# Gated two-axis Toeplitz neural operator over eight 64×64 images

A Trainium2 kernel in raw Bass, and a series of changes to it. Each change is traced through the code, then its result is given.

The work is split into two halves of four images, each walked in 32 steps that are grouped as eight chunks of four. In the projection phase Pool scales `x` by its reciprocal norm, the tensor engine transposes it into PSUM bank 6, the scalar engine copies the high part to `xh`, the Vector engine writes the remainder to `xl`, and the tensor engine forms three products per weight before Silu fills `v` and a `u` tile that SP stores to DRAM. In `phase_c` the Vector engine builds Toeplitz matrices for 36 units of eight channels from staged coefficients, the tensor engine convolves along both axes, and the results are copied back into `v`. SP then reloads `u`, Pool gates it by `v`, and the gated tile is transposed, split and projected out, for the first half while the second half is being projected. Every engine runs its own queue, and counting semaphores are the only order between queues.

## The inputs

The reference program's inputs, by name, type and shape:

~~~text
x: float32 [8, 64, 64, 96]
L0_conv_u_w: float32 [288, 96]
L0_conv_u_b: float32 [288]
L0_conv_v_w: float32 [288, 96]
L0_conv_v_b: float32 [288]
L0_conv_o_w: float32 [96, 288]
L0_conv_o_b: float32 [96]
L0_conv_rpe1_pos_w: float32 [256, 1]
L0_conv_rpe1_pos_b: float32 [256]
L0_conv_rpe1_lw: float32 [3, 256, 256]
L0_conv_rpe1_lb: float32 [3, 256]
L0_conv_rpe1_out_w: float32 [288, 256]
L0_conv_rpe1_out_b: float32 [288]
L0_conv_rpe2_pos_w: float32 [256, 1]
L0_conv_rpe2_pos_b: float32 [256]
L0_conv_rpe2_lw: float32 [3, 256, 256]
L0_conv_rpe2_lb: float32 [3, 256]
L0_conv_rpe2_out_w: float32 [288, 256]
L0_conv_rpe2_out_b: float32 [288]
~~~

## The kernel

This version passes the check below. Parts that the changes do not touch are left out, as marked.

~~~python
import itertools
import concourse.bass as bass
from concourse import mybir
from contextlib import ExitStack
IMAGES, HEIGHT, WIDTH, E = 8, 64, 64, 96
D = 288
RPE, LAYERS = 256, 3
EPS = 1e-8
P = 128
H = P // 2
NB = 4
STEPS = HEIGHT // 2
HALVES = IMAGES // NB
ALL_STEPS = HALVES * STEPS
KE = E + 1
NCH = 3
KW = (P, P, D - 2 * P)
REST = 3 * KW[2]
UNIT = 8
UNITS = D // UNIT
RC = RPE // P
TOK = NB * P
CH = 4
CHUNKS = STEPS // CH
PAIRS = 4
STAGES = 3
EARLY = 256
ROOT_GUESS = 0x1FBD1DF5
def tno_kernel(nc, x, x_eT, u_wT, u_b, v_wT, v_b, o_wT, o_b, pos_w, pos_b, lwT, lb, out_wT, out_b, out):
    f32, f32r, i32 = mybir.dt.float32, mybir.dt.float32r, mybir.dt.int32
    ALU, ACT, AX = mybir.AluOpType, mybir.ActivationFunctionType, mybir.AxisListType
    ctx = ExitStack()
    with ctx:
        base = -(-nc.sbuf_base // 32) * 32
        def place(name, shape, offset, dtype=f32):
            return nc.alloc_sbuf_tensor_at(name, shape, dtype, offset=base + offset)
        V_BYTES = STEPS * D * NB * 4
        v = place("v", [P, D // 2, STEPS * NB, 2], 0)
        free_rows = place("free_rows", [P, D // 2, 2, P], 0)
        def rows(first, count, width=P, partitions=slice(0, P)):
            return free_rows[partitions, first:first + count, 1, 0:width]
        CHUNK_ROWS = CH * NB
        FREE_CHUNKS = CHUNKS // 2
        LW = FREE_CHUNKS * CHUNK_ROWS
        OW = LW + 2 * LAYERS * RC * RC
        OB = OW + 2 * RC * NCH
        RH = OB + 2 * NCH
        RSQ, RIN, W_RAW = RH + 2 * RC, RH + 4 * RC, RH + 6 * RC
        X_FREE = W_RAW + 2 * NCH
        assert X_FREE + CHUNK_ROWS <= D // 2
        def lw_row(n, o, layer, c):
            return LW + ((n * RC + o) * LAYERS + layer) * RC + c
        def by_network(first):
            return rows(first, 2 * RC).rearrange("p (n c) k -> p n c k", n=2)
        r_h, r_sq, r_in = by_network(RH), by_network(RSQ), by_network(RIN)
        V = V_BYTES
        U_BYTES = D * NB * 4
# ... lines 58 to 60 left out
        XHL = [22528, 32768]
# ... lines 62 to 68 left out
        def x_chunk(c):
            if c < FREE_CHUNKS:
                return rows(CHUNK_ROWS * c, CHUNK_ROWS, E)
            if c == FREE_CHUNKS:
                return free_rows[:, X_FREE:X_FREE + CHUNK_ROWS, 1, P - E:P]
            return x_late[c - FREE_CHUNKS - 1][:]
        x_n = place("x_n", [P, CH * NB, E], V + 22528)
        stage_place = [place(f"stage{k}", [P, 2, H, UNIT], V + U_BYTES * k) for k in range(CH)]
        STAGE_PLACES = ((0, 1, 3), (0, 1, 2))
# ... lines 78 to 90 left out
        K = V + 55552
# ... lines 92 to 100 left out
        def u_tile(half, r):
            return u_out if half or r % 2 else u_in[:, 2]
        ps = ctx.enter_context(nc.psum_tensor("ps", [P, 8, 512], f32))
        X_BANK, O_BANK, Y_BANK = 6, 7, 4
        VT_BANK = 4
        SET_BANK = [0, 2]
        A_SETS, R_BANK = 3, 7
        def pair_banks(half, t, pair):
            return 2 * ((PAIRS * t + pair) % A_SETS if half == 0 else pair % 2)
        u_dram = nc.dram_tensor("u_dram", (HALVES, STEPS, P, D * NB), f32, kind="Internal").ap()
        a_dram = nc.dram_tensor("a_dram", (2, UNITS, P, UNIT), f32, kind="Internal").ap()
        def sem(name):
            return ctx.enter_context(nc.semaphore(name))
# ... lines 114 to 124 left out
        xa_loaded = [sem(f"xa_loaded{k}") for k in range(2)]
        x_scaled, x_transposed, xh_ready, xl_ready = (
            sem("x_scaled"), sem("x_transposed"), sem("xh_ready"), sem("xl_ready"))
        projected, silu_done = sem("projected"), sem("silu_done")
        rows_set, g_rows_set = sem("rows_set"), sem("g_rows_set")
        ua_stored = [sem(f"ua_stored{k}") for k in range(2)]
        ub_stored = sem("ub_stored")
        u_loaded = [sem(f"u_loaded{k}") for k in range(CH)]
        ug_part, ug_ready, y_transposed = sem("ug_part"), sem("ug_ready"), sem("y_transposed")
        gh_ready, gl_ready = sem("gh_ready"), sem("gl_ready")
        o_projected, o_ready = sem("o_projected"), sem("o_ready")
        xe_loaded = [[sem(f"xe_loaded{h}{k}") for k in range((2, CH)[h])] for h in range(2)]
        o_stored = [[sem(f"o_stored{h}{k}") for k in range((2, CH)[h])] for h in range(2)]
        stage_loaded = [sem(f"stage_loaded{k}") for k in range(STAGES)]
        toepA_ready, toepB_ready = sem("toepA_ready"), sem("toepB_ready")
        vt_transposed, vt_ready = sem("vt_transposed"), sem("vt_ready")
        toep_zeroed = sem("toep_zeroed")
        columns_done, conv_done = sem("columns_done"), sem("conv_done")
        conv_out, conv_crossed = sem("conv_out"), sem("conv_crossed")
        FIRST = 2
        WARM = (12, 34, 8)
        A_UNITS = 4
        A_PARTS = UNITS // A_UNITS
        RPE_LOADS = 1 + 2 * (RC + RC + 1)
        def wait(engine, semaphore, count):
            if isinstance(count, int) and count <= 0:
                return
            engine.wait_ge(semaphore, count)
        def chunks(engine, body, alone=1, after=None, tail=2):
            for c in range(alone):
                body(c, c == 0, False)
            if after:
                after()
            with engine.Fori(alone, CHUNKS - tail) as c:
                body(c, False, False)
            for c in range(CHUNKS - tail, CHUNKS):
                body(c, False, c == CHUNKS - 1)
        Y_PARTS, TILES = 3, 4
        def conv_through(engine, half, unit):
            before = half * (Y_PARTS * (UNITS - 1) + 1)
            if unit < UNITS - 1:
                engine.wait_ge(conv_out, before + Y_PARTS * (unit + 1))
            else:
                engine.wait_ge(conv_out, before + Y_PARTS * unit + 1)
                engine.wait_ge(conv_crossed, 2 * (half + 1))
        block = ctx.enter_context(nc.Block())
        @block.sync
        def _(sp):
            def rows_of(half, step, steps, i):
                j, first = step // (STEPS // 2), STEPS * half + 2 * (step % (STEPS // 2))
                return x[first:first + 2 * steps].rearrange("s (q c) (j i e) -> j i c (s q) e", q=2, j=2, i=2)[j, i]
            def tokens_of(array, half, step):
                j, first = step // (STEPS // 2), STEPS * half + 2 * (step % (STEPS // 2))
                return array[first:first + 2].rearrange("s e (j m) -> j e s m", j=2)[j]
            def load_x_all(c):
                wait(sp, x_all_loaded, 32 * c)
                for i in range(2):
                    sp.dma_start(x_chunk(c)[H * i:H * i + H], rows_of(0, CH * c, CH, i)).then_inc(x_all_loaded, 16)
# ... lines 183 to 209 left out
            def store_a(part):
                sp.wait_ge(a_ready, 2)
                units = slice(A_UNITS * part, A_UNITS * (part + 1))
                for n in range(2):
                    sp.dma_start(a_dram[n, units].rearrange("u k c -> k u c"),
                                 r_a[:, n].rearrange("p (u c) -> p u c", c=UNIT)[:, units]).then_inc(a_stored, 16)
            def load_norms(j):
                sp.wait_ge(norms_summed, 1 + CHUNKS + j)
                for i in range(2):
                    sp.dma_start(x_n[H * i:H * i + H], rows_of(1, CH * j, CH, i)).then_inc(xn_loaded, 16)
            def load_xa(t, r):
                for i in range(2):
                    sp.dma_start(xa[r % 2][H * i:H * i + H], rows_of(1, t, 1, i)).then_inc(xa_loaded[r % 2], 16)
            def load_u(half, t, r):
                sp.dma_start(u_in[:, r % CH].rearrange("p n c -> p (n c)"),
                             u_dram[half, bass.ds(t, 1)].rearrange("s p m -> p (s m)")).then_inc(u_loaded[r % CH], 16)
            def store_u(half, t, source, stored):
                sp.wait_ge(silu_done, PAIRS * (STEPS * half + t) + PAIRS)
                sp.dma_start(u_dram[half, bass.ds(t, 1)].rearrange("s p m -> p (s m)"),
                             source.rearrange("p n c -> p (n c)")).then_inc(stored, 16)
            def load_xe(half, t, r):
                k = r % (2, CH)[half]
                sp.dma_start((x_e, x_e1)[half][:, k].rearrange("e (s m) -> e s m", s=2), tokens_of(x_eT, half, t)
                             ).then_inc(xe_loaded[half][k], 16)
            def store_out(half, t, r):
                k = r % (2, CH)[half]
                sp.wait_ge(o_ready, STEPS * half + t + 1)
                sp.dma_start(tokens_of(out, half, t), (x_e, x_e1)[half][:, k].rearrange("e (s m) -> e s m", s=2)
                             ).then_inc(o_stored[half][k], 16)
            def load_stage(half, n):
                k = n % STAGES
                if n >= STAGES:
                    sp.wait_ge(toepA_ready, UNITS * half + n - STAGES + 1)
                    sp.wait_ge(toepB_ready, 2 * (UNITS * half + n - STAGES + 1))
                src = a_dram[0, n]
                runs = bass.AP(src.tensor, src.offset, [[UNIT, H], [UNITS * P * UNIT, 2], [1, H * UNIT]])
                for i in range(2):
                    sp.dma_start(stage[half][k][H * i:H * i + H].rearrange("p a k c -> p a (k c)"), runs
                                 ).then_inc(stage_loaded[k], 16)
            def phase_a(c, first, last):
                if c + 3 < CHUNKS:
                    load_x_all(c + 3)
                for r in range(CH):
                    if last and r == 1:
                        sp.wait_ge(a_stored, 32 * A_PARTS)
                        for n in range(STAGES):
                            load_stage(0, n)
                    store_u(0, CH * c + r, u_tile(0, r), ua_stored[r % 2])
                    part = CH * (c - LAYERS - 1) + r
                    if 0 <= part < A_PARTS:
                        store_a(part)
            for c in range(CHUNKS):
                phase_a(c, c == 0, c == CHUNKS - 1)
            def phase_c(half):
# ... lines 264 to 276 left out
                else:
                    sp.wait_ge(ub_stored, 16 * STEPS)
                    load_u(1, 3, 3)
                for k in range(STAGES):
                    n = UNITS - STAGES + k
                    sp.wait_ge(toepA_ready, UNITS * half + n + 1)
                    sp.wait_ge(toepB_ready, 2 * (UNITS * half + n + 1))
# ... lines 284 to 287 left out
            def phase_b0():
                sp.wait_ge(x_transposed, STEPS + 1)
                load_xa(2, 2)
                def body(c, first, last):
                    for r in range(CH):
                        t = CH * c + r
                        if not (first and r == 0) and not (last and r > 0):
                            sp.wait_ge(y_transposed, NCH * t)
                            load_u(0, t + 3, r + 3)
                        if t + 3 < STEPS:
                            sp.wait_ge(x_transposed, STEPS + t + 2)
                            load_xa(t + 3, r + 1)
                        if not first or r >= 2:
                            sp.wait_ge(o_stored[0][r % 2], 32 * c + 16 * (r // 2))
                            load_xe(0, t, r)
                        if not (first and r == 0):
                            store_out(0, t - 1, r + 1)
                        if t == STEPS - 1:
                            sp.wait_ge(y_transposed, NCH * t)
                            for n in range(STAGES):
                                load_stage(1, n)
                        store_u(1, t, u_out, ub_stored)
                for c in range(CHUNKS):
                    body(c, c == 0, c == CHUNKS - 1)
                store_out(0, STEPS - 1, STEPS - 1)
            def phase_b1():
                def body(c, first, last):
                    for r in range(CH):
                        t = CH * c + r
                        if not (first and r == 0) and not (last and r > 0):
                            sp.wait_ge(y_transposed, NCH * STEPS + NCH * t)
                            load_u(1, t + 3, r + 3)
                        if not first or r >= 2:
                            store_out(1, t - 2, r + 2)
                        if not first:
                            sp.wait_ge(o_stored[1][r], 16 * c)
                            load_xe(1, t, r)
                for c in range(CHUNKS):
                    body(c, c == 0, c == CHUNKS - 1)
                for t in range(STEPS - 2, STEPS):
# ... lines 328 to 337 left out
        def _(pool):
# ... lines 339 to 348 left out
            nc.gpsimd.tensor_copy(r_pos[:], r_posi[:]).then_inc(positions, 1)
            def scale(xs, source, r):
                factor = rn[:, bass.ds(xs * NB, NB)].unsqueeze(2).to_broadcast([P, NB, E])
                nc.gpsimd.tensor_tensor(out=xa[r % 2][:], in0=source, in1=factor, op=ALU.mult).then_inc(x_scaled, 1)
            def scale_a0(t, c, r):
                pool.wait_ge(norms_ready, 1 if isinstance(t, int) and t < FIRST else c + 2)
                wait(pool, x_transposed, t - 1)
                scale(t, x_chunk(c)[:, NB * r:NB * (r + 1)], r)
            def scale_a1(t, loads, chunk, r):
                pool.wait_ge(norms_ready, CHUNKS + chunk + 2)
                pool.wait_ge(xa_loaded[r % 2], 32 * loads)
                scale(STEPS + t, xa[r % 2][:], r)
            def square(source, target):
                nc.gpsimd.tensor_tensor(out=target, in0=source, in1=source, op=ALU.mult).then_inc(squared, 1)
            def square_a0(c, r):
                if r == 0:
                    pool.wait_ge(x_all_loaded, 32 * (c + 1))
                    pool.wait_ge(norms_summed, c + 1)
                square(x_chunk(c)[:, NB * r:NB * (r + 1)], x_sq[:, NB * r:NB * (r + 1)])
            def square_a1(j):
                pool.wait_ge(xn_loaded, 32 * (j + 1))
                square(x_n[:], x_n[:])
            def split_low(n, w):
                pool.wait_ge(w_split, n + 1)
                nc.gpsimd.tensor_tensor(out=w[:, 1].rearrange("p (h q) -> p h q", h=NCH),
                                        in0=rows(W_RAW + NCH * n, NCH, E, slice(0, KE)),
                                        in1=w[:, 0].rearrange("p (h q) -> p h q", h=NCH).bitcast(f32), op=ALU.subtract
                                        ).then_inc(w_lows, 1)
            for t, (n, w) in enumerate(((0, wv), (1, wu))):
                scale_a0(t, 0, t)
                split_low(n, w)
            for r in range(CH):
                square_a0(1, r)
            def phase_a(c, first, last):
                for r in range(CH):
                    if not (first and r < FIRST):
                        scale_a0(CH * c + r, c, r)
                    if c < CHUNKS - 2:
                        for k in (((), (), (0,), (1, 2, 3)) if first else ((), (0,), (1,), (2, 3)))[r]:
                            square_a0(c + 2, k)
            for c in range(CHUNKS):
                phase_a(c, c == 0, c == CHUNKS - 1)
            def zero(tile, count):
                for k in range(2):
                    nc.gpsimd.memset(tile[H * k:H * k + H, :, H - H * k:P - H * k], 0.0).then_inc(toep_zeroed, 1)
                    pool.wait_ge(toep_zeroed, count + k + 1)
            pool.wait_ge(projected, PAIRS * STEPS)
            zero(toepB[0], 0)
            pool.wait_ge(ua_stored[1], 16 * (STEPS // 2))
            zero(toepB[1], 2)
            for j in range(CHUNKS):
                square_a1(j)
            for t in range(2):
                scale_a1(t, 1, 0, t)
            def gate(half, t, r, loads, start=0, end=D):
                pool.wait_ge(u_loaded[r % CH], 16 * CHUNKS * half + 16 * loads)
                tile = u_in[:, r % CH, :, start:end].rearrange("p n (c e) -> p n c e", e=2)
                return nc.gpsimd.tensor_tensor(
                    out=tile, in0=tile, in1=v[:, start // 2:end // 2, bass.ds(t * NB, NB)].rearrange("p c n e -> p n c e"),
                    op=ALU.mult)
            def open_b(half):
                conv_through(pool, half, EARLY // UNIT - 1)
                gate(half, 0, 0, 1, 0, EARLY).then_inc(ug_part, 1)
                conv_through(pool, half, UNITS - 1)
                pool.wait_ge(ug_part, half + 1)
                gate(half, 0, 0, 1, EARLY, D).then_inc(ug_ready, 1)
            open_b(0)
            def body0(c, first, last):
                for r in range(CH):
                    t = CH * c + r
                    if not (last and r == CH - 1):
                        gate(0, t + 1, r + 1, c + 1 + (r + 1) // CH).then_inc(ug_ready, 1)
                    if not (last and r >= CH - 2):
                        scale_a1(t + 2, 2 * c + (r // 2 + 2), c + (r + 2) // CH, r)
            chunks(pool, body0)
            pool.wait_ge(projected, 2 * PAIRS * STEPS)
            zero(toepB[0], 4)
            pool.wait_ge(ub_stored, 16 * STEPS)
            zero(toepB[1], 6)
            open_b(1)
            def body1(c, first, last):
                for r in range(CH):
                    if not (last and r == CH - 1):
                        gate(1, CH * c + (r + 1), r + 1, c + 1 + (r + 1) // CH).then_inc(ug_ready, 1)
            chunks(pool, body1)
        @block.scalar
        def _(act):
            def high_x(xs, r, bank=X_BANK):
                act.wait_ge(x_transposed, xs + 1)
                wait(act, projected, PAIRS * (xs - 1))
                nc.scalar.copy(xh[r % 2][0:E], ps[0:E, bank]).then_inc(xh_ready, 1)
            def silu(xs, pair, target, source):
                act.wait_ge(projected, PAIRS * xs + (pair + 1))
                nc.scalar.activation(target, source, ACT.Silu).then_inc(silu_done, 1)
            def projection(half, t, pair):
                bank = pair_banks(half, t, pair)
                return ps[:, bank:bank + 2, 0:D]
            def silu_v(half, t, pair):
                if half:
                    act.wait_ge(ug_ready, t + 1)
                silu(STEPS * half + t, pair, v[:, :, bass.ds(t * NB + 2 * pair, 2)],
                     projection(half, t, pair).rearrange("p n (c e) -> p c n e", e=2))
            def silu_u(half, t, pair, tile, stored, count):
                wait(act, stored, count)
                silu(STEPS * half + t, 2 + pair, tile[:, 2 * pair:2 * pair + 2], projection(half, t, 2 + pair))
            def high_g(m, k, bank, tile, free):
                act.wait_ge(y_transposed, NCH * m + (k + 1))
                wait(act, o_projected, free)
                if k < 2:
                    nc.scalar.copy(tile[:, 2 * k], ps[:, bank]).then_inc(gh_ready, 1)
                else:
                    w = KW[2]
                    nc.scalar.copy(tile[0:w, 4], ps[0:w, bank]).then_inc(gh_ready, 1)
                    nc.scalar.copy(tile[2 * w:3 * w, 4], ps[0:w, bank]).then_inc(gh_ready, 1)
            act.wait_ge(weights_loaded, 4 * 16)
            for n, w in enumerate((wv, wu)):
                nc.scalar.copy(w[:, 0].rearrange("p (h q) -> p h q", h=NCH), rows(W_RAW + NCH * n, NCH, E, slice(0, KE))
                               ).then_inc(w_split, 1)
            high_x(0, 0)
            def phase_a(c, first, last):
                for r in range(CH):
                    t = CH * c + r
                    opening = first and r < FIRST
                    if not opening and not (last and r == CH - 1):
                        high_x(t + 1, r + 1)
                    for pair in range(2):
                        silu_v(0, t, pair)
                    if opening:
                        high_x(t + 1, r + 1)
                    for pair in range(2):
                        silu_u(0, t, pair, u_tile(0, r), ua_stored[r % 2], 16 * (2 * c + r // 2))
            for c in range(CHUNKS):
                phase_a(c, c == 0, c == CHUNKS - 1)
            def phase_c(half):
                def evacuate_vt(n):
                    N = UNITS * half + n
                    act.wait_ge(vt_transposed, N + 1)
                    wait(act, conv_done, N - 1)
                    nc.scalar.copy(vt[n % 2][:], ps[:, VT_BANK:VT_BANK + 2].rearrange("p b (c m) -> p (b c) m", m=P)
                                   ).then_inc(vt_ready, 1)
                def evacuate_y(n):
                    act.wait_ge(conv_done, UNITS * half + n + 1)
                    bank, pair, pairs = SET_BANK[n % 2], UNIT // 2 * n, UNIT // 4
                    nc.scalar.copy(v[:, pair:pair + pairs],
                                   ps[:, bank].rearrange("p (c e m) -> p c m e", e=2, m=P)).then_inc(conv_out, 1)
                    for i in range(2 if n < UNITS - 1 else 0):
                        to, of = slice(H * i, H * i + H), slice(H - H * i, P - H * i)
                        nc.scalar.copy(v[to, pair + pairs:pair + 2 * pairs],
                                       ps[of, bank + 1].rearrange("p (c e m) -> p c m e", e=2, m=P)
                                       ).then_inc(conv_out, 1)
                evacuate_vt(0)
                for n in range(UNITS):
# ... lines 501 to 504 left out
                    elif half == 0:
                        high_x(STEPS, 0)
                evacuate_y(UNITS - 1)
            def body0(c, first, last):
# ... lines 509 to 527 left out
            def body1(c, first, last):
                for r in range(CH):
                    t = CH * c + r
                    for k in range(NCH):
                        high_g(STEPS + t, k, NCH * (r % 2) + k, g1[r % 2], 0 if first and r < 2 else STEPS + t - 1)
# ... lines 533 to 537 left out
        def _(dve):
            links = [0]
            def link(instruction):
                links[0] += 1
                instruction.then_inc(dve_chain, 1)
                dve.wait_ge(dve_chain, links[0])
            def inverse(total, root, inv):
                ts, stt = nc.vector.tensor_scalar, nc.vector.scalar_tensor_tensor
# ... lines 546 to 552 left out
            def set_x_rows(k):
                nc.vector.memset(xh[k][E:KE].bitcast(f32), 1.0).then_inc(rows_set, 1)
                nc.vector.memset(xl[k][E:KE].bitcast(f32), 0.0).then_inc(rows_set, 1)
            for k in range(2):
                set_x_rows(k)
            def norms(first_step, steps, batch, layer=None):
                cols = steps * NB
                wide = cols if layer is None else cols + 2
                total, root, inv = (n_tmp[:, k, 0:wide] for k in range(3))
                small = [lambda: nc.vector.tensor_scalar(total[:, 0:cols], total[:, 0:cols], 1.0 / E, None, ALU.mult)]
                small += inverse(total, root, inv)
                small += [lambda: nc.vector.reciprocal(rn[:, bass.ds(first_step * NB, cols)], root[:, 0:cols])]
                links = len(small) - 1
                def piece(k):
                    if k == 0:
                        dve.wait_ge(norms_summed, batch + 1)
                        if layer is not None:
                            dve.wait_ge(rpe_summed, layer + 1)
                            nc.vector.tensor_scalar(total[:, cols:wide], ps[:, R_BANK, 0:2 * P:P], 1.0 / RPE, None, ALU.mult)
                    else:
                        dve.wait_ge(norm_chain, links * batch + k)
                    small[k]().then_inc(norm_chain if k < links else norms_ready, 1)
                    if k == links and layer is not None:
                        link(nc.vector.reciprocal(inv[:, cols:wide], root[:, cols:wide]))
                        for n in range(2):
                            nc.vector.tensor_scalar(r_diag[:, n], ident[:], inv[:, cols + n:cols + n + 1], None,
                                                    ALU.mult).then_inc(rpe_diag, 1)
                return [lambda k=k: piece(k) for k in range(len(small))]
            def sum_squares(steps, x2, batch, squares):
                dve.wait_ge(squared, squares)
                nc.vector.reduce_sum(n_tmp[:, 0, 0:steps * NB], x2, axis=AX.X).then_inc(norms_summed, 1)
            def sum_a0(c):
                sum_squares(CH, x_sq[:], c + 1, CH * c)
            def sum_a1(j):
                sum_squares(CH, x_n[:], 1 + CHUNKS + j, CH * (CHUNKS - 1) + j + 1)
            def norms_a0(c, layer=None):
                return norms(CH * c, CH, c + 1, layer)
            def norms_a1(j):
                return norms(STEPS + CH * j, CH, 1 + CHUNKS + j)
            def run(pieces):
                for piece in pieces:
                    piece()
            def rpe_square():
                nc.vector.tensor_tensor(out=rows(RSQ, 2 * RC), in0=rows(RH, 2 * RC), in1=rows(RH, 2 * RC), op=ALU.mult
                                        ).then_inc(rpe_squared, 1)
            def rpe_norm(layer):
                dve.wait_ge(rpe_spread, layer + 1)
                for c in range(RC):
                    nc.vector.scalar_tensor_tensor(out=r_in[:, :, c], in0=r_h[:, :, c], scalar=0.0,
                                                   in1=ps[:, R_BANK, 0:2 * P].rearrange("p (n k) -> p n k", n=2),
                                                   op0=ALU.max, op1=ALU.mult).then_inc(rpe_normed, 1)
            def rpe_finish(layer):
                if layer == 0:
                    dve.wait_ge(rpe_loaded, RPE_LOADS * 16)
                dve.wait_ge(rpe_layer, layer + 1)
                for n in range(2):
                    for c in range(RC):
                        last = nc.vector.tensor_scalar(
                            r_h[:, n, c], ps[:, R_BANK, (RC * n + c) * P:(RC * n + c + 1) * P],
                            r_lb[:, n, layer, c:c + 1], None, ALU.add)
                link(last)
                rpe_square()
            def rpe_out(n):
                dve.wait_ge(rpe_layer, LAYERS + 1 + n)
                nc.vector.tensor_copy(r_a[:, n], ps[:, R_BANK, 0:D]).then_inc(a_ready, 1)
            def low_x(xs, r, bank=X_BANK):
                dve.wait_ge(xh_ready, xs + 1)
                nc.vector.tensor_tensor(out=xl[r % 2][0:E], in0=ps[0:E, bank], in1=xh[r % 2][0:E].bitcast(f32),
                                        op=ALU.subtract).then_inc(xl_ready, 1)
            def squares_of(first, steps):
                tiles = slice(NB * first, NB * (first + steps))
                link(nc.vector.tensor_tensor(out=x_sq[:, tiles], in0=x_chunk(0)[:, tiles], in1=x_chunk(0)[:, tiles],
                                             op=ALU.mult))
                nc.vector.reduce_sum(n_tmp[:, 0, 0:steps * NB], x_sq[:, tiles], axis=AX.X).then_inc(norms_summed, 1)
            dve.wait_ge(pos_loaded, 2 * 16)
            dve.wait_ge(positions, 2)
            for n in range(2):
                for c in range(RC):
                    last = nc.vector.tensor_scalar(r_h[:, n, c], r_pos[:], r_pw[:, 0, n, c:c + 1],
                                                   r_pw[:, 1, n, c:c + 1], ALU.mult, ALU.add)
            link(last)
            rpe_square()
            dve.wait_ge(x_first_loaded, 32)
            squares_of(0, FIRST)
            run(norms(0, FIRST, 0))
            dve.wait_ge(x_all_loaded, 32)
            squares_of(FIRST, CH - FIRST)
            low_x(0, 0)
            opening = norms(FIRST, CH - FIRST, 1, 0)
            run(opening[:9])
            low_x(1, 1)
            run(opening[9:])
            def phase_a(c, first, last):
                networks = isinstance(c, int) and c <= LAYERS
                for r in range(CH):
                    if not (last and r == CH - 1) and not (first and r == 0):
                        low_x(CH * c + (r + 1), r + 1)
                    if first and r == 0:
                        sum_a0(1)
                    if r == 0 and not last:
                        pieces = norms_a0(c + 1, c if networks and not first else None)
                    if r < 2 and not last:
                        half_way = len(pieces) // 2
                        if first:
                            half_way = (0, len(pieces))[r]
                            run(pieces[0:half_way])
                        else:
                            run(pieces[half_way * r:half_way * (r + 1)])
                    if networks and r == 2:
                        rpe_norm(c)
                    if networks and r == 3:
                        if c < LAYERS:
                            rpe_finish(c)
                        else:
                            rpe_out(0)
                    if isinstance(c, int) and c == LAYERS + 1 and r == 0:
                        rpe_out(1)
                    if r == 3 and not (isinstance(c, int) and c >= CHUNKS - 2):
                        sum_a0(c + 2)
            chunks(dve, phase_a, LAYERS + 2)
            def split_wo():
                w, bias = KW[2], slice(REST, REST + 2)
                dve.wait_ge(wo_loaded, 6 * 16)
                nc.vector.tensor_copy(wo[:, 0:4:2], wo_raw[:, 0:2]).then_inc(wo_split, 1)
                nc.vector.tensor_copy(wo[0:REST + 2, 4], wo_raw[0:REST + 2, 2]).then_inc(wo_split, 1)
                nc.vector.tensor_scalar(minus[bias], ident[bias, REST + 1:REST + 2], -1.0, None, ALU.mult
                                        ).then_inc(wo_split, 1)
                dve.wait_ge(wo_split, 3)
                nc.vector.tensor_tensor(out=wo[:, 1:4:2], in0=wo_raw[:, 0:2], in1=wo[:, 0:4:2].bitcast(f32),
                                        op=ALU.subtract).then_inc(wo_split, 1)
# ... lines 683 to 687 left out
            def phase_c(half):
                def toeplitz(axis, n):
                    N = UNITS * half + n
                    dve.wait_ge(stage_loaded[n % STAGES], 32 * ((UNITS // STAGES) * half + n // STAGES + 1))
                    if axis == 0:
                        nc.vector.tensor_copy(
# ... lines 694 to 696 left out
                    for k in range(2):
                        rows = slice(H * k, H * k + H)
                        nc.vector.tensor_copy(
                            toepB[n % 2][rows, :, rows],
                            stage[half][n % STAGES][rows, axis].rearrange("p k c -> p c k")[:, :, ::-1]
                        ).then_inc(toepB_ready, 1)
                toeplitz(0, 0)
                if half:
                    add_x(0, STEPS - 1, STEPS - 1, 16 * (STEPS // 2))
                dve.wait_ge(projected, PAIRS * STEPS * (half + 1))
                toeplitz(1, 0)
                toeplitz(0, 1)
                if half:
                    dve.wait_ge(ub_stored, 16 * STEPS)
                else:
                    dve.wait_ge(ua_stored[1], 16 * (STEPS // 2))
                toeplitz(1, 1)
                for n in range(UNITS):
                    if n + 2 < UNITS:
                        dve.wait_ge(columns_done, TILES * (UNITS * half + n + 1))
                        toeplitz(0, n + 2)
                    if half == 0 and n % 4 == 3 and n // 4 < CHUNKS:
                        sum_a1(n // 4)
                        pieces = iter(norms_a1(n // 4))
                    if half == 0 and n >= 3:
                        run(itertools.islice(pieces, 4))
                    if n + 2 < UNITS:
                        dve.wait_ge(conv_done, UNITS * half + n + 1)
                        toeplitz(1, n + 2)
                if half == 0:
                    set_x_rows(0)
                dve.wait_ge(conv_done, UNITS * (half + 1))
                n = UNITS - 1
                for i in range(2):
                    to, of = slice(H * i, H * i + H), slice(H - H * i, P - H * i)
                    nc.vector.tensor_copy(v[to, UNIT // 2 * n + UNIT // 4:UNIT // 2 * (n + 1)],
                                          ps[of, SET_BANK[n % 2] + 1].rearrange("p (c e m) -> p c m e", e=2, m=P)
                                          ).then_inc(conv_crossed, 1)
                if half == 0:
                    low_x(STEPS, 0)
            def set_rows(half, tiles):
                for tile in tiles:
                    nc.vector.memset(tile[REST:REST + 2, 4].bitcast(f32), 1.0).then_inc(g_rows_set, 1)
            def low_g(m, k, bank, tile):
                dve.wait_ge(gh_ready, (NCH + 1) * m + (k + 1 if k < 2 else k + 2))
                w = KW[k]
                low = tile[:, 2 * k + 1] if k < 2 else tile[w:2 * w, 4]
                high = tile[:, 2 * k] if k < 2 else tile[0:w, 4]
                nc.vector.tensor_tensor(out=low, in0=ps[0:w, bank], in1=high.bitcast(f32),
                                        op=ALU.subtract).then_inc(gl_ready, 1)
            def add_x(half, t, r, loads):
                k = r % (2, CH)[half]
                tile = (x_e, x_e1)[half][:, k]
                dve.wait_ge(xe_loaded[half][k], loads)
                dve.wait_ge(o_projected, STEPS * half + t + 1)
                bank = O_BANK if half == 0 else 6 + r % 2
                nc.vector.tensor_tensor(out=tile, in0=ps[0:E, bank], in1=tile, op=ALU.add).then_inc(o_ready, 1)
            def body0(c, first, last):
                for r in range(CH):
                    t = CH * c + r
                    start = first and r == 0
                    if not start and not (last and r == CH - 1):
                        low_x(STEPS + t + 1, r + 1)
                    banks = [Y_BANK + (NCH * r + k) % 2 for k in range(NCH)]
                    low_g(t, 0, banks[0], g)
                    low_g(t, 1, banks[1], g)
                    if not start:
                        add_x(0, t - 1, r + 1, 32 * c + 16 * ((r - 1) // 2) + 16)
                    low_g(t, 2, banks[2], g)
# ... lines 766 to 784 left out
        def _(pe):
# ... lines 786 to 792 left out
            def rpe_spreads(layer):
                pe.wait_ge(rpe_diag, 2 * (layer + 1))
                for n in range(2):
                    last = nc.tensor.matmul(ps[:, R_BANK, n * P:(n + 1) * P], r_ones[:], r_diag[:, n],
                                            start=True, stop=True)
                last.then_inc(rpe_spread, 1)
# ... lines 799 to 809 left out
            def rpe_result(n):
                pe.wait_ge(rpe_normed, RC * (LAYERS + 1))
                wait(pe, a_ready, n)
                for c in range(RC):
# ... lines 814 to 817 left out
            SPLIT = ((0, 0), (1, 0), (0, 1))
            def transpose_x(xs, r, bank=X_BANK):
                pe.wait_ge(x_scaled, xs + 1)
                wait(pe, xl_ready, xs)
                for n in range(NB):
                    last = nc.tensor.transpose(ps[0:E, bank, n * P:(n + 1) * P], xa[r % 2][:, n], ident[:])
                last.then_inc(x_transposed, 1)
            def project(half, xs, r, pair):
                pe.wait_ge(xl_ready, xs + 1)
                wait(pe, silu_done, PAIRS * xs + pair + 1 - (A_SETS if half == 0 else 2))
                w = (wv, wu)[pair // 2]
                bank = pair_banks(half, xs, pair)
                for n in range(2 * (pair % 2), 2 * (pair % 2) + 2):
                    for k, (xp, wp) in enumerate(SPLIT):
                        last = nc.tensor.matmul(ps[:, bank + n % 2, 0:D], (xh, xl)[xp][r % 2][:, n * P:(n + 1) * P],
                                                w[:, wp], start=(k == 0), stop=(k == len(SPLIT) - 1))
                last.then_inc(projected, 1)
            def transpose_g(half, t, r, k, bank, free, early=False):
                m = STEPS * half + t
                if early:
# ... lines 838 to 842 left out
                for n in range(NB):
                    last = nc.tensor.transpose(columns[:, n // 2, n % 2], u_in[:, r % CH, n, k * P:k * P + KW[k]], ident[:])
                last.then_inc(y_transposed, 1)
            def project_out(m, tile, bank, free, which=range(NCH)):
                for k in which:
                    if k == 0:
# ... lines 849 to 857 left out
            def warm(count):
                for _ in range(count):
                    nc.tensor.transpose(ps[:, VT_BANK, 0:P], ident[:], ident[:])
# ... lines 861 to 869 left out
            def phase_a(c, first, last):
                for r in range(CH):
                    t = CH * c + r
                    opening = first and r < FIRST
                    if not opening and not (last and r == CH - 1):
                        transpose_x(t + 1, r + 1)
                    if c <= LAYERS and r == 0 and c:
                        rpe_sums(c)
                    if c <= LAYERS and r == 2:
                        rpe_spreads(c)
                    if c < LAYERS and r == 3:
                        rpe_layers(c)
                    if c == LAYERS and r == 3:
                        rpe_result(0)
                    if c == LAYERS + 1 and r == 0:
                        rpe_result(1)
                    for pair in range(PAIRS):
                        if first and r == 0 and pair == 2:
                            pe.wait_ge(w_lows, 2)
                        project(0, t, r, pair)
                        if opening and pair == 1:
                            transpose_x(t + 1, r + 1)
            for c in range(CHUNKS):
                phase_a(c, c == 0, c == CHUNKS - 1)
            def phase_c(half):
                def transpose_v(n):
                    N = UNITS * half + n
# ... lines 897 to 901 left out
                def along_columns(n):
                    N = UNITS * half + n
# ... lines 904 to 914 left out
                def along_rows(n):
                    N = UNITS * half + n
# ... lines 917 to 924 left out
                    last.then_inc(conv_done, 1)
                pe.wait_ge(silu_done, PAIRS * STEPS * (half + 1) - 2)
                transpose_v(0)
                for n in range(UNITS):
                    if n < 2:
                        pe.wait_ge(silu_done, PAIRS * STEPS * (half + 1) - 1 + n)
                    along_columns(n)
                    if n + 1 < UNITS:
# ... lines 933 to 985 left out
def kernel(**inputs):
# ... lines 987 to 1006 left out
    for name, a in arrays.items():
        a = _np.ascontiguousarray(a)
        ins[f"in_{name}"] = a
        args.append(nc.dram_tensor(f"in_{name}", a.shape, _mybir.dt.from_np(a.dtype), kind="ExternalInput").ap())
    args.append(nc.dram_tensor("out_0", (ALL_STEPS, E, TOK), _mybir.dt.float32, kind="ExternalOutput").ap())
# ... lines 1012 to 1016 left out
~~~

## The check

Each version is built for the chip and then run in the instruction-level simulator with its race detector on. The run must end, and the outputs must be finite and agree with the reference within bounds. A version can fail by a data race (a PSUM bank conflict among them), a semaphore race, a deadlock, NaN or inf, wrong values, a read of memory that it has not written, or a refusal by the build. The simulator fills memory that was never written with NaN and refuses most reads of bytes that still belong to an earlier tile.

## Change 1, to the kernel above

~~~diff
--- before.py
+++ after.py
@@ -304,8 +304,10 @@
                             store_out(0, t - 1, r + 1)
                         if t == STEPS - 1:
                             sp.wait_ge(y_transposed, NCH * t)
-                            for n in range(STAGES):
+                            for n in range(2):
                                 load_stage(1, n)
+                            sp.wait_ge(y_transposed, NCH * (t + 1))
+                            load_stage(1, 2)
                         store_u(1, t, u_out, ub_stored)
                 for c in range(CHUNKS):
                     body(c, c == 0, c == CHUNKS - 1)
@@ -377,11 +379,13 @@
             for t, (n, w) in enumerate(((0, wv), (1, wu))):
                 scale_a0(t, 0, t)
                 split_low(n, w)
-            for r in range(CH):
-                square_a0(1, r)
+            for r in range(FIRST, CH):
+                scale_a0(r, 0, r)
+                for k in range(2 * (r - FIRST), 2 * (r - FIRST) + 2):
+                    square_a0(1, k)
             def phase_a(c, first, last):
                 for r in range(CH):
-                    if not (first and r < FIRST):
+                    if not first:
                         scale_a0(CH * c + r, c, r)
                     if c < CHUNKS - 2:
                         for k in (((), (), (0,), (1, 2, 3)) if first else ((), (0,), (1,), (2, 3)))[r]:
~~~

The last `load_stage(1, 2)` of `phase_b0` now waits for `y_transposed` at `NCH * (t + 1)`, and Pool scales steps 2 and 3 among the chunk-1 squares, before `phase_a`. Two things are to be checked: whether `y_transposed` can reach that count before `store_u(1, t, u_out, ub_stored)` is issued, and whether `scale_a0(3, 0, 3)` gets its `norms_ready` and `x_transposed` counts without the squares queued behind it.

At `t == STEPS - 1` the new count is 96, which includes the three transposes of step 31. They read `u_in` slot 3 after Pool's gate, whose load SP issues at t = 28, together with the last `load_xa`. The store of step 30 and `load_xe(0, t, r)` also stand ahead of the new wait. Behind it stay `load_stage(1, 2)`, the last `store_u` and `store_out(0, STEPS - 1, STEPS - 1)`. The `store_u` waits for `silu_done` at 256, so none of those silus can depend on it; the `store_out` waits for `o_ready` at 32, which itself follows the transposes of step 31. The waits of Pool and Vector for `ub_stored` at `16 * STEPS` stand after `chunks(pool, body0)` and inside `phase_c(1)`. Count 96 arrives first, and the store follows.

The scale of step 3 waits for `norms_ready` 2 and `x_transposed` 2. The first ends `opening`, whose sums for `x` come from the Vector engine's own `squares_of(FIRST, CH - FIRST)`, and whose two others, behind `rpe_summed`, come from the tensor engine, which needs none of Pool's squares for them. Pool's squares feed `sum_a0(1)`, issued after `opening`. The second needs `x_scaled` 2 and `xl_ready` 1, from Pool's second scale and `low_x(0, 0)`. Neither needs the squares queued behind, and `if not first:` keeps `x_scaled` in step order.

Verdict: it passes the check.

Result: the version passed the check.

## Change 2, to the kernel above

~~~diff
--- before.py
+++ after.py
@@ -142,6 +142,7 @@
         columns_done, conv_done = sem("columns_done"), sem("conv_done")
         conv_out, conv_crossed = sem("conv_out"), sem("conv_crossed")
         FIRST = 2
+        HIGH_FROM = LAYERS + 2
         WARM = (12, 34, 8)
         A_UNITS = 4
         A_PARTS = UNITS // A_UNITS
@@ -470,7 +471,8 @@
                     t = CH * c + r
                     opening = first and r < FIRST
                     if not opening and not (last and r == CH - 1):
-                        high_x(t + 1, r + 1)
+                        if c < HIGH_FROM:
+                            high_x(t + 1, r + 1)
                     for pair in range(2):
                         silu_v(0, t, pair)
                     if opening:
@@ -619,6 +621,10 @@
                 dve.wait_ge(xh_ready, xs + 1)
                 nc.vector.tensor_tensor(out=xl[r % 2][0:E], in0=ps[0:E, bank], in1=xh[r % 2][0:E].bitcast(f32),
                                         op=ALU.subtract).then_inc(xl_ready, 1)
+            def high_x(xs, r, bank=X_BANK):
+                dve.wait_ge(x_transposed, xs + 1)
+                dve.wait_ge(projected, PAIRS * (xs - 1))
+                nc.vector.tensor_copy(xh[r % 2][0:E], ps[0:E, bank]).then_inc(xh_ready, 1)
             def squares_of(first, steps):
                 tiles = slice(NB * first, NB * (first + steps))
                 link(nc.vector.tensor_tensor(out=x_sq[:, tiles], in0=x_chunk(0)[:, tiles], in1=x_chunk(0)[:, tiles],
@@ -646,6 +652,8 @@
                 networks = isinstance(c, int) and c <= LAYERS
                 for r in range(CH):
                     if not (last and r == CH - 1) and not (first and r == 0):
+                        if not isinstance(c, int) or c >= HIGH_FROM:
+                            high_x(CH * c + (r + 1), r + 1)
                         low_x(CH * c + (r + 1), r + 1)
                     if first and r == 0:
                         sum_a0(1)
~~~

From chunk `HIGH_FROM` of `phase_a` on, the copy of `ps` into `xh` moves from the scalar engine to the Vector engine, just before `low_x`. Two things are to be checked: whether each step's `xh_ready` increment comes exactly once and in step order across both hand-overs, up to `high_x(STEPS, 0)`, and whether the `projected` wait keeps `xh[r % 2]` unwritten until its earlier `project` reads finish.

`HIGH_FROM` is 5, and `if c < HIGH_FROM:` leaves the scalar engine steps 0 to 20, the last at c = 4, r = 3. On the Vector engine `chunks(dve, phase_a, LAYERS + 2)` passes integers 0 to 4, one `Fori` trip for chunk 5, then 6 and 7. The new test holds for these last three, so steps 21 to 31 are copied there once each. Ahead of copy 21 stands `low_x` of step 20, which waits for `xh_ready` 21, all the scalar engine's increments for steps 0 to 20. At the return, the scalar engine has first waited for `projected` 125 in `silu_v` of step 31. That project waits for `xl_ready` 32, hence `xh_ready` 32, so `high_x(STEPS, 0)` adds the 33rd.

Tile `xh[r % 2]` last held step xs - 2. `PAIRS * (xs - 1)` counts four increments for each step through xs - 2; for 21 it is 80, through step 19. Those projects waited for their own `xl_ready`, so `low_x` had read the tile too. `low_x` already stood behind these two waits through `xh_ready`, so no new dependency closes a circle. It still waits for `xh_ready` at `xs + 1`, now from the Vector engine's own copy, so its read of `xh` is ordered too.

Verdict: it passes the check.

Result: the version passed the check.

## Change 3, to the kernel above

~~~diff
--- before.py
+++ after.py
@@ -636,6 +636,7 @@
             squares_of(0, FIRST)
             run(norms(0, FIRST, 0))
             dve.wait_ge(x_all_loaded, 32)
+            dve.wait_ge(x_scaled, 1)
             squares_of(FIRST, CH - FIRST)
             low_x(0, 0)
             opening = norms(FIRST, CH - FIRST, 1, 0)
@@ -647,7 +648,7 @@
                 for r in range(CH):
                     if not (last and r == CH - 1) and not (first and r == 0):
                         low_x(CH * c + (r + 1), r + 1)
-                    if first and r == 0:
+                    if first and r == 1:
                         sum_a0(1)
                     if r == 0 and not last:
                         pieces = norms_a0(c + 1, c if networks and not first else None)
~~~

The Vector engine now waits for `x_scaled` before its second `squares_of`, and issues `sum_a0(1)` at `r == 1` of the first chunk instead of `r == 0`. Two things are to be checked: whether Pool's first `scale_a0` needs nothing that the Vector engine issues after that wait, and whether `low_x` for step 2 can complete before `sum_a0(1)` raises `norms_summed`.

`scale_a0` for step 0 waits for `norms_ready` at 1; its `x_transposed` count is -1, which `wait` skips. That one count is the last piece of `run(norms(0, FIRST, 0))`, issued by the Vector engine ahead of the new line. Pool's printed instruction before the scale is the copy to `r_pos`, which raises `positions`, and the Vector engine has already passed `dve.wait_ge(positions, 2)`. So `x_scaled` reaches 1 with nothing owed from behind the wait.

At r = 1 `low_x` of step 2 waits for `xh_ready` 3, which leads through `x_transposed` 3 to `x_scaled` 3, Pool's scale of step 2. That scale needs `norms_ready` 2, from `opening`, and `x_transposed` 1. Ahead of it Pool has the chunk-1 squares, whose `norms_summed` wait is 2, given by the two `squares_of` calls. Pool's wait for 3 is in `square_a0` of chunk 2, which follows the scale at r = 2. `low_x` therefore completes, and `sum_a0(1)` raises the third count just before `run(pieces[0:half_way])`, where `norms_a0(1)` waits for it; at r = 0 that slice is empty.

Verdict: it passes the check.

Result: the version passed the check.
